# A change to a kernel

A Trainium2 kernel in raw Bass. Each change is traced through the code before it is run; then its result is given, and at the end why.

## The kernel

This version passes the check below. Parts that the changes do not touch are left out, as marked.

~~~python
from contextlib import ExitStack
import numpy as np
import concourse.bass as bass
from concourse import mybir
F32 = mybir.dt.float32
BF16 = mybir.dt.bfloat16
U32 = mybir.dt.uint32
I32 = mybir.dt.int32
ALU = mybir.AluOpType
ACT = mybir.ActivationFunctionType
AX = mybir.AxisListType
P = 128
# ... lines 13 to 18 left out
E = 8
# ... lines 20 to 27 left out
PARTS3 = 2
TOKENS3 = B * S // PARTS3
TILES = 2 * NT // PARTS3 + E - 1
PLACES3 = TOKENS3 + P
SLOTS3 = PARTS3 * E * PLACES3 + P
ALL3 = PARTS3 * TILES
# ... lines 34 to 49 left out
SPILL_SLOTS = {1: (1, 0), 6: (1, 1), 22: (2, 0), 30: (2, 1), 46: (3, 0), 54: (3, 1)}
# ... lines 51 to 84 left out
VECTOR_WHOLE = words(" ".join([
# ... lines 86 to 89 left out
    GATES.format("g0."), TILE_STEPS.format("t0.") if PARTS3 == 2 else "", GATES.format("g1."), TILE_STEPS.format(f"t{PARTS3 - 1}.")]))
SCALAR_WHOLE = words("s1.exp vk.t vk.w g0.exp g1.exp")
GPSIMD_WHOLE = words("two eps mhalf half heads ones onesb zeros bf " + " ".join(f"{w}.gt {w}.lt {w}.sgn {w}.d {w}.w" for w in ("up", "dn")) + " ids vp0 vp1 ids1a ids1b")
# ... lines 93 to 122 left out
class Steps:
    def __init__(self, sem, engine, chunk_steps, whole_steps):
        self.sems = [sem(f"{engine}_chunk{c}") for c in range(B)] + [sem(f"{engine}_whole")]
# ... lines 126 to 137 left out
    at, ramp = [0] * B, -LEAD
# ... lines 139 to 147 left out
def build_program(nc, args, out):
    ctx = ExitStack()
    with ctx:
        def sb(name, shape, dt=F32):
            return ctx.enter_context(nc.sbuf_tensor(name, shape, dt))
        def sem(name):
            return ctx.enter_context(nc.semaphore(name))
        V = Steps(sem, "vector", VECTOR_STEPS, VECTOR_WHOLE)
        A = Steps(sem, "scalar", SCALAR_STEPS, SCALAR_WHOLE)
        PO = Steps(sem, "gpsimd", GPSIMD_STEPS, GPSIMD_WHOLE)
        T = Steps(sem, "tensor", TENSOR_STEPS, TENSOR_WHOLE)
        vec, act, pool, pe, sp = nc.vector, nc.scalar, nc.gpsimd, nc.tensor, nc.sync
# ... lines 160 to 165 left out
        def view(base, at, shape, dt=F32, parts=P):
# ... lines 167 to 205 left out
                self.bn6, self.mv = sb(f"bn6_{c}", [P, CT, 6]), sb(f"mv{c}", [P, CT, 2])
                self.A, self.B = 2 * c, 2 * c + 1
        lanes = [Lane(c) for c in range(B)]
        slot_at = [lanes[s // 2].big + 2048 * (s % 2) for s in range(NB)]
        OQ = [view(arena, slot_at[s], [R, S], BF16) for s in range(NB)]
        OK = [view(arena, slot_at[s] + 1024, [R, S], BF16) for s in range(NB)]
        operands = [view(arena, lanes[c].big, [2, 2 * R * S], BF16) for c in range(2)]
        max_at = [lanes[0].big + 4096, lanes[1].big + 4096, 0, LANE]
        MQK = [view(arena, max_at[s], [2 * S], BF16) for s in range(NB)]
        MQ = [view(arena, max_at[s], [S], BF16) for s in range(NB)]
        MK = [view(arena, max_at[s] + 256, [S], BF16) for s in range(NB)]
        PB = view(arena, lanes[2].big, [2, R, S])
        VP = view(VPAD, 0, [UNITS, CT, R * 32]).rearrange("p u j (r d) -> p u j r d", r=R)
        W1E = view(VPAD, 0, [E, 512])
        W2E = view(VPAD, 4096, [E, 4, D])
        WE3 = view(VPAD, 0, [E * 768])
        x3 = [view(arena, lanes[0].tiles + ROW3 * i, [ROW3]) for i in range(NTILE)]
        xT3 = [view(arena, lanes[0].tiles + ROW3 * NTILE + P * i, [P]) for i in range(4)]
        gate3, h3 = ([view(arena, lanes[1].tiles + n + 256 * i, [256]) for i in range(4)] for n in (0, 1024))
        hT3 = [view(arena, lanes[2].tiles + 256 * i, [256]) for i in range(4)]
        y3 = [view(arena, lanes[3].tiles + D * i, [D]) for i in range(NTILE)]
        w_in, w_out0, w_fc = view(W0, 0, [5 * D]), view(W0, 640, [D]), view(W0, 768, [512])
        w_pr, w_up, w_dn = view(W0, 1280, [4, D]), view(W0, 1792, [512]), view(W0, 2304, [4, D])
        win, wout2, wout, wout1 = view(W0, 0, [P]), view(W0, 128, [D]), view(W0, 1024, [NJ, D]), view(W0, 2048, [D], parts=64)
        w2qkv, w2p = view(W0, 2816, [3 * D]), view(W0, 3200, [D])
        w3qkv, w3o = view(W0, 2176, [3 * D]), view(W0, 2560, [D])
        over_w, under_w = view(VPAD, 0, [2, 512]), view(VPAD, 1024, [2, 512])
        oT = view(arena, lanes[3].big + 512, [S])
        s1w, s2w = view(arena, lanes[0].tail, [512]), view(arena, lanes[1].tail, [4, D])
        eb2 = [view(arena, lanes[2 + e // 4].tail + D * (e % 4), [D]) for e in range(E)]
        masks = ("causal_kq", "causal_qk", "alibi_kq", "alibi_qk", "tri")
        cst = {n: view(VPAD, 2048 + P * i, [P]) for i, n in enumerate(masks)}
        cst["ident"], cst["headmean"] = sb("c_ident", [P, P])[:], sb("c_headmean", [P, P])[:]
        bf = {n: sb("b_" + n, [P, P], BF16) for n in ("ident",) + masks}
        ident = cst["ident"]
        rank, slopes, qscale2 = sb("rank", [P, E]), sb("slopes", [P, H]), sb("qscale2", [P, 1])
        ones, onesb = sb("ones", [P, P]), sb("onesb", [P, P], BF16)
        half, mhalf, two, eps32 = (sb(n, [P, CT if n in ("half", "mhalf") else 1]) for n in ("half", "mhalf", "two", "eps32"))
        zeros = sb("zeros", [P, ROW3])
        n1, n2 = sb("n1", [P, 1]), sb("n2", [P, 1])
        wqkv1, wo1 = sb("wqkv1", [P, 3, D]), sb("wo1", [P, D])
        wsum, thr = sb("wsum", [P, 2]), sb("thr", [P, 4])
        negm, nmp = sb("negm", [P, 2, R, CT]), sb("nmp", [P, 2, R, CT], BF16)
        mT, rden = sb("mT", [32, NB, P], BF16), sb("rden", [P, R * CT])
        rw1, sb1, sb2, eb1 = sb("rw1", [P, E]), sb("sb1", [P, 4]), sb("sb2", [P, D]), sb("eb1", [P, E, 4])
        LG, M1, M2, G2 = (sb(n, [P, NT, E]) for n in ("LG", "M1", "M2", "G2"))
        mk, mk2, slot, kept = (sb(n, [P, NT]) for n in ("mk", "mk2", "slot", "kept"))
        M1b, slot_row = sb("M1b", [P, NT, E], BF16), sb("slot_row", [P, E])
        scatter_to, token_rows = sb("scatter_to", [P, 2, NT], U32), sb("token_rows", [P, 2, NT])
        share = sb("share", [P, 2, NT])
        b2q, b2v, b2p = sb("b2q", [P, 2]), sb("b2v", [P, D]), sb("b2p", [P, D])
        binr = sb("binr", [P, 1])
        cw1, cb1, cw2 = (sb(n, [P, NJ]) for n in ("cw1", "cb1", "cw2"))
        cb2, cb2w, bout = sb("cb2", [64, 1]), sb("cb2w", [64, P]), sb("bout", [P, D])
        b3o, tr3, q3, vkc = sb("b3o", [P, D]), sb("tr3", [P, 2]), sb("q3", [P, 1]), sb("vkc", [P, 1])
        of_head, vks, turned_wq, vkw = sb("of_head", [P, H]), sb("vks", [P, H]), sb("turned_wq", [P, D]), sb("vkw", [P, H])
        vvr, vv9, void_score = sb("vvr", [P, D]), sb("vv9", [P, H, HD + 1]), sb("void_score", [P, NT, H])
        void_at, void_p = sb("void_at", [P, 2, R, CT]), sb("void_p", [P, 2, CT, R])
        void_add, total = sb("void_add", [P, 2, CT, R, HD + 1]), sb("total", [P, CT * R, HD + 1])
        rw3, lng = sb("rw3", [P, E]), sb("lng", [P, 2])
        steps3, upto, tile3 = sb("steps3", [P, 16]), sb("upto", [P, E, E]), sb("tile3", [P, 1 + PARTS3, TILES])
        base3, share3, place3 = sb("base3", [P, 2 * PARTS3, E]), sb("share3", [P, 2, NT]), sb("place3", [P, 2, NT])
        to3, name3 = sb("to3", [P, 2, NT], U32), sb("name3", [P, NTILE], U32)
        need, passed, weigh = sb("need", [P, E]), sb("passed", [P, E]), sb("weigh", [P, E])
        counts, expert, begin = sb("counts", [P, E, 16]), sb("expert", [P, TILES]), sb("begin", [P, TILES])
        ahead, own3 = sb("ahead", [P, TILES, E]), sb("own3", [P, TILES, E])
        expert_at, row_at = sb("expert_at", [P, PARTS3 * TILES], I32), sb("row_at", [P, PARTS3 * TILES], I32)
        tail_at = sb("tail_at", [P, PARTS3 * E], I32)
        slots_x = nc.dram_tensor("slots_x", (SLOTS, ROW), F32, kind="Internal").ap()
        slots3 = nc.dram_tensor("slots3", (SLOTS3, ROW3), F32, kind="Internal").ap()
        rows_y = nc.dram_tensor("rows_y", (2 * B * S, D), F32, kind="Internal").ap()
        score_q = nc.dram_tensor("score_q", (B, 3, HD, H, S), BF16, kind="Internal").ap()
        score_k = nc.dram_tensor("score_k", (B, HD, 3, H, S), BF16, kind="Internal").ap()
        max_parts = nc.dram_tensor("max_parts", (2, B, 4, HD, H, 2, S), BF16, kind="Internal").ap()
        fixed_rows = nc.dram_tensor("fixed_rows", (2, NLIN + 2, 2, R, S), BF16, kind="Internal").ap()
        rows16 = nc.dram_tensor("rows16", (2, NLIN + 2, S), BF16, kind="Internal").ap()
        max_rows16 = nc.dram_tensor("max_rows16", (3, 8, S), BF16, kind="Internal").ap()
        out_tiles = out.rearrange("b (j p) d -> p (b j) d", p=P)
        x_in = [sem(f"x_in{c}") for c in range(B)]
        const_in, ident_in, mask_in, win_in, fc_in = (sem(n) for n in ("const_in", "ident_in", "mask_in", "win_in", "fc_in"))
# ... lines 286 to 292 stand in the diff
            sem(n) for n in ("copied3", "gated3", "stored3", "silu3", "hidden3", "named3"))
        found3 = [sem(f"found3_{c}") for c in range(B)]
        zeroed, cast16, shared_in, bias_in = (
            sem(n) for n in ("zeroed", "cast16", "shared_in", "bias_in"))
        rows_in, blanked = [sem(f"rows_in{c}") for c in range(2)], [sem(f"blanked{c}") for c in range(2)]
        max_spilled, score_spilled = [sem(f"max_spilled{c}") for c in range(B)], [sem(f"score_spilled{c}") for c in range(B)]
        max_in = [sem(f"max_in{s}") for s in range(NB)]
        score_in = [sem(f"score_in{s}") for s in range(NB)]
        image_rows, blank_rows = sem("image_rows"), sem("blank_rows")
        max_row = [sem(f"max_row{s}") for s in range(NB)]
        ring_filled, ring_free, scored, exped = (sem(n) for n in ("ring_filled", "ring_free", "scored", "exped"))
        valued, evacuated, max_high, max_low, inverted = (
            sem(n) for n in ("valued", "evacuated", "max_high", "max_low", "inverted"))
        void_low, void_max, void_sum, void_exp, void_part, void_added = (
            sem(n) for n in ("void_low", "void_max", "void_sum", "void_exp", "void_part", "void_added"))
        token_in = sem("token_in")
        scattered, gathered = [sem(f"scattered{n}") for n in range(3)], [sem(f"gathered{c}") for c in range(B)]
        expert_x, returned, expert_w = [sem(f"expert_x{k}") for k in range(B)], [sem(f"returned{k}") for k in range(B)], sem("expert_w")
        out_done = sem("out_done")
        ATT = [dict(causal=True, kq="causal_kq", qk="causal_qk", lin=False, slope=False, void=False),
               dict(causal=False, kq="alibi_kq", qk=None, lin=True, slope=True, void=False),
               dict(causal=False, kq=None, qk=None, lin=False, slope=False, void=True)]
        def max_job(t):
            return t + LEAD if t + LEAD < JOBS else None
        def turned_unit(t):
            n = t + LEAD - 9
            return n // 8 if n >= 0 and n % 8 == 0 and n // 8 < UNITS else None
        def exp_job(t):
            return t if 0 <= t < JOBS else None
        def value_block(t):
            return t // 2 - 1 if t % 2 == 1 and 0 <= t // 2 - 1 < UNITS * CT else None
        def output_unit(t):
            return (t - 13) // 8 if t >= 13 and (t - 13) % 8 == 0 else None
        def slots():
            return range(-LEAD, JOBS + 6)
        ring_use, ring_freed, score_use = {}, [], {}
        uses_of_scores = freed = 0
        for a in range(3):
            for t in slots():
                job, turned, ex, done = max_job(t), turned_unit(t), exp_job(t), output_unit(t)
                if job is not None:
                    ring_use[a, "max", job] = len(ring_freed)
                    ring_freed.append((ring_free, freed + 1))
                    freed += 1
                if ex is not None:
                    score_use[a, ex] = uses_of_scores
                    uses_of_scores += 2
                if turned is not None:
                    ring_use[a, "turned", turned] = len(ring_freed)
                    freed += 1
                    ring_freed.append((ring_free, freed))
                if done is not None:
                    ring_use[a, "output", done] = len(ring_freed)
                    freed += 1
                    ring_freed.append((ring_free, freed))
        def scores_of_unit(a, u):
            return score_use[a, 8 * u + 7] + 2
        def slope(g, r):
            return float(2.0 ** (-0.5 * (g * R + r + 1)))
        def key_rows(a):
            return NCOMBO + (NLIN if ATT[a]["lin"] else 0)
        def sync_program():
            def load(s, dst, src):
                sp.dma_start(dst, src).then_inc(s, 16)
            def maxima_load(a, u):
                s, which = u % NB, 1 if ATT[a]["lin"] else 0
                c, heads = u // G, slice(u % G * R, u % G * R + R)
                if u % G == 0:
                    sp.wait_ge(max_spilled[c], 16 * 3 * (a + 1))
                sp.dma_start(MQK[s], max_parts[which, c, :, :, heads].rearrange("j d r n q -> r (j d) (n q)")).then_inc(max_in[s], 16)
            def score_load(a, u):
                s, c, heads = u % NB, u // G, slice(u % G * R, u % G * R + R)
                if u % G == 0:
                    sp.wait_ge(score_spilled[c], 16 * 4 * (a + 1))
                if u >= NB:
                    sp.wait_ge(scored, scores_of_unit(a, u - NB))
                sp.dma_start(OQ[s][0:NCOMBO].rearrange("p r q -> p (r q)"),
                             score_q[c, :, :, heads].rearrange("i d r q -> (i d) (r q)").unsqueeze(1).broadcast_to([3 * HD, 3, R * S])
                             ).then_inc(score_in[s], 16)
                sp.dma_start(OK[s][0:NCOMBO].rearrange("p r q -> p (r q)"),
                             score_k[c, :, :, heads].rearrange("d j r q -> (d j) (r q)").unsqueeze(0).broadcast_to([3, 3 * HD, R * S])
                             ).then_inc(score_in[s], 16)
            def attention(a):
                for t in range(JOBS):
                    if t in SPILL_SLOTS or t % 8 == 0 and t // 8 + 3 < UNITS:
                        sp.wait_ge(scored, score_use[a, t] + 1)
                    if t in SPILL_SLOTS:
                        c, part = SPILL_SLOTS[t]
                        (max_spills, score_spills)[part](c, f"p{a + 1}", a)
                    if t % 8 == 0 and t // 8 + 3 < UNITS:
                        maxima_load(a, t // 8 + 3)
                        score_load(a, t // 8 + 3)
            def constant_rows(a, c):
                n = NLIN + 2 if ATT[a]["lin"] else 2
                sp.wait_ge(blanked[c], a + 1)
                load(rows_in[c], operands[c][NCOMBO:NCOMBO + n], fixed_rows[1 if ATT[a]["lin"] else 0, 0:n].rearrange("x n r q -> x (n r q)"
                                                                                                              ).unsqueeze(1).broadcast_to([n, 2, 2 * R * S]))
            def max_spills(c, tag, a):
                sp.wait_ge(*V.at(c, tag + ".mid"))
                for j, (q, k) in enumerate(((0, 3), (0, 4), (1, 3))):
                    sp.dma_start(max_parts[1 if ATT[a]["lin"] else 0, c, j].rearrange("d h n q -> (d h) n q"),
                                 lanes[c].pieces[:, q:k + 1:k - q]).then_inc(max_spilled[c], 16)
            def score_spills(c, tag, a):
                sp.wait_ge(*V.at(c, tag + ".low"))
                for i in range(3):
                    sp.dma_start(score_k[c, :, i], lanes[c].parts[:, 1, i]).then_inc(score_spilled[c], 16)
                sp.dma_start(score_q[c].rearrange("i d h q -> (d h) i q"), lanes[c].parts[:, 0]).then_inc(score_spilled[c], 16)
            def spills_and_first_loads(a, tag):
                max_spills(0, tag, a)
                constant_rows(a, 0)
                maxima_load(a, 0)
                score_spills(0, tag, a)
                maxima_load(a, 1)
                score_load(a, 0)
                score_load(a, 1)
                constant_rows(a, 1)
                maxima_load(a, 2)
                score_load(a, 2)
            for c in range(B):
                load(x_in[c], lanes[c].X, args["x"][c].rearrange("(j p) d -> p j d", p=P))
            load(tern_in, w_up, args["L0_ffn_w_up"])
            load(tern_in, w_dn, args["L0_ffn_w_down"].rearrange("(f p) d -> p f d", p=P))
            load(l0_in, cst["headmean"], args["c_headmean"])
            load(fc_in, n2[:], args["L0_attn_norm2_w"])
            load(fc_in, w_fc, args["L0_attn_fc_w"])
            load(l0_in, w_out0, args["L0_attn_out_proj_w"])
            load(l0_in, w_pr, args["L0_attn_proj_w"].rearrange("(f p) d -> p f d", p=P))
            for n in masks:
                load(mask_in, cst[n], args["c_" + n])
            load(token_in, token_rows[:], args["c_token_rows"])
            for t, n in ((rank, "c_rank"), (slopes, "c_slopes"), (qscale2, "c_qscale2")):
                load(const_in, t[:], args[n])
            for i, n in enumerate(("q_heads", "k_heads", "v_heads")):
                load(l1_in, wqkv1[:, i], args["L1_attn_" + n])
            load(l1_in, wo1[:], args["L1_attn_output_proj"])
            load(moe_in, rw1[:], args["L1_ffn_router_w"])
            load(moe_in, sb1[:], args["L1_ffn_sb1"])
            load(moe_in, sb2[:], args["L1_ffn_sb2"].unsqueeze(0).broadcast_to([P, D]))
            load(moe_in, eb1[:], args["L1_ffn_b1"].rearrange("e p f -> p e f"))
            load(l2_in, b2q[:], args["L2_attn_b_qk"])
            load(l2_in, b2v[:], args["L2_attn_b_v"].unsqueeze(0).broadcast_to([P, D]))
            load(l2_in, b2p[:], args["L2_attn_b_proj"].unsqueeze(0).broadcast_to([P, D]))
            for t, n in ((binr, "bin_"), (cw1, "W1"), (cb1, "b1"), (cw2, "W2"), (cb2, "b2")):
                load(l2_in, t[:], args["L2_ffn_" + n])
            load(l2_in, bout[:], args["L2_ffn_bout"].unsqueeze(0).broadcast_to([P, D]))
            load(l3_in, b3o[:], args["L3_attn_b_out"].unsqueeze(0).broadcast_to([P, D]))
            load(l3_in, tr3[:], args["L3_attn_trace_tf"])
            load(l3_in, vkc[:], args["L3_attn_void_k"])
            load(l3_in, rw3[:], args["L3_ffn_router_w"])
            load(l3_in, lng[:], args["L3_ffn_ln"])
            for t, n in ((steps3, "c_steps"), (upto, "c_upto"), (tile3, "c_tiles"), (base3, "c_base")):
                load(route3_in, t[:], args[n])
            load(l3_in, of_head[:], args["c_heads"])
            load(l3_in, vvr[:], args["L3_attn_void_v"].unsqueeze(0).broadcast_to([P, D]))
            sp.wait_ge(cast16, 48)
            load(blank_rows, fixed_rows.rearrange("w x n r q -> (w x) (n r q)"),
                 max_rows16[2:3].rearrange("w x q -> w (x q)").broadcast_to([2 * (NLIN + 2), 2 * R * S]))
            for c in range(B):
                load(image_rows, max_parts[0, c, 3].rearrange("d h n q -> d (h n) q"), max_rows16[2].unsqueeze(1).broadcast_to([8, 2 * H, S]))
                for n in range(2):
                    load(image_rows, max_parts[1, c, 3, :, :, n], max_rows16[n].unsqueeze(1).broadcast_to([8, H, S]))
            sp.wait_ge(blank_rows, 16)
            load(image_rows, fixed_rows[0, 0:2, 1], rows16[1, NLIN:].unsqueeze(1).broadcast_to([2, R, S]))
            load(image_rows, fixed_rows[1, 0:NLIN, 0], rows16[0, 0:NLIN].unsqueeze(1).broadcast_to([NLIN, R, S]))
# ... lines 457 to 463 stand in the diff
            attention(0)
            load(shared_in, s1w, args["L1_ffn_sw1"])
            load(shared_in, s2w, args["L1_ffn_sw2"].rearrange("(f p) d -> p f d", p=P))
            for e in range(E):
                load(bias_in, eb2[e], args["L1_ffn_b2"][e:e + 1].broadcast_to([P, D]))
            for c in range(B):
                sp.wait_ge(*T.at(c, "p1.tr"))
            load(l2w_in, w2qkv, args["L2_attn_W_qkv"])
            load(l2w_in, w2p, args["L2_attn_W_proj"])
            load(l2w_in, win, args["L2_ffn_Win"])
            load(l2w_in, wout2, args["L2_ffn_Wout_rep"])
            load(l2w_in, wout1, args["L2_ffn_Wout"])
            load(l3w_in, w3qkv, args["L3_attn_w_qkv"])
            load(l3w_in, w3o, args["L3_attn_w_out"])
            sp.wait_ge(valued, UNITS * CT)
            load(expert_w, W1E, args["L1_ffn_w1"].rearrange("e d f -> d e f"))
            load(expert_w, W2E, args["L1_ffn_w2"].rearrange("e (f p) d -> p e f d", p=P))
            for k in range(B):
                sp.wait_ge(returned[k], 16 * 2 * ET)
            for c in range(B):
                for n in range(2):
                    load(gathered[c], lanes[c].found[:, n], rows_y.rearrange("(n c j p) d -> n c p j d", n=2, c=B, p=P)[n, c])
            spills_and_first_loads(1, "p2")
            attention(1)
            spills_and_first_loads(2, "p3")
            attention(2)
            sp.wait_ge(valued, 3 * UNITS * CT)
            we3 = WE3.rearrange("p (e n) -> p e n", e=E)
            load(ffn3_in, we3[:, :, 0:512], args["L3_ffn_gate_up_w"].rearrange("e d f -> d e f"))
            for f in range(2):
                load(ffn3_in, we3[:, :, 512 + f * D:512 + f * D + D], args["L3_ffn_down_w"].rearrange("e (f p) d -> f p e d", p=P)[f])
            def rows_back(part):
                for i in range(NTILE):
                    sp.wait_ge(returned3[i], 16 * (((part + 1) * TILES - 1 - i) // NTILE + 1))
                for c in range(part * B // PARTS3, (part + 1) * B // PARTS3):
                    for n in range(2):
                        load(found3[c], lanes[c].found[:, n], rows_y.rearrange("(n c j p) d -> n c p j d", n=2, c=B, p=P)[n, c])
            def store(c):
                sp.wait_ge(*V.at(c, "e.ln"))
                sp.dma_start(out_tiles[:, c * CT:(c + 1) * CT, :], lanes[c].X).then_inc(out_done, 16)
            for part in range(PARTS3):
                sp.wait_ge(*V.at(WHOLE, f"t{part}.tail"))
# ... lines 506 to 515 stand in the diff
                        sp.wait_ge(hidden3, t - NTILE + 1)
                        sp.wait_ge(named3, t - NTILE + 1)
                    at = nc.values_load(row_at[0:1, t:t + 1], engines=[mybir.EngineType.SP], min_val=0, max_val=SLOTS3 - P,
                                        skip_runtime_bounds_check_because="the row is clamped to the last tile of the table")
                    load(tile_in[t % NTILE], x3[t % NTILE], slots3[bass.ds(at, P)])
                    if t == TILES + NTILE + 3:
                        rows_back(0)
            if PARTS3 == 2:
                store(0)
                store(1)
            rows_back(PARTS3 - 1)
            for c in range((PARTS3 - 1) * 2, B):
                store(c)
            sp.wait_ge(out_done, 16 * B)
        def tensor_program():
            def turn(c, b, src, name):
                for j in range(CT):
                    t = pe.transpose(PS[:, b, j * P:(j + 1) * P], src[:, j, :], ident)
                t.then_inc(*T.did(c, name))
            def product(c, b, w, x, name):
                pe.matmul(bank(b), w, x, start=True, stop=True).then_inc(*T.did(c, name))
            def token_major(c, b, lhs, rhs, nf, name):
                for j in range(CT):
                    for f in range(nf):
                        mm = pe.matmul(PS[:, b, j * D:(j + 1) * D], lhs(f, j), rhs(f), start=(f == 0), stop=(f == nf - 1))
                mm.then_inc(*T.did(c, name))
            def weight_sums():
                pe.wait_ge(*PO.at(WHOLE, "ones"))
                pe.wait_ge(*V.at(WHOLE, "dn.sum"))
                pe.matmul(PS[:, 7, 0:2], ones[:], wsum[:], start=True, stop=True).then_inc(*T.did(WHOLE, "sums"))
            def turned_input(c, tag, done):
                pe.wait_ge(*V.at(c, done))
                turn(c, lanes[c].A, lanes[c].X, tag + ".tr")
            def projections(c, tag, wq, wk):
                L = lanes[c]
                pe.wait_ge(*A.at(c, tag + ".xT"))
                product(c, L.B, wq, L.xT, tag + ".q")
                product(c, L.A, wk, L.xT, tag + ".k")
            def value_projection(c, tag, wv):
                L = lanes[c]
                pe.wait_ge(*A.at(c, tag + ".q"))
                token_major(c, L.B, lambda f, j: L.xT[:, j * P:(j + 1) * P], lambda f: wv, 1, tag + ".v")
            def turned_output(c, tag, a):
                pe.wait_ge(*ring_freed[ring_use[a, "output", UNITS - 1]])
                turn(c, lanes[c].A, lanes[c].O, tag + ".tr")
            def out_projection(c, tag, w):
                L = lanes[c]
                pe.wait_ge(*A.at(c, tag + ".xT"))
                token_major(c, L.B, lambda f, j: L.xT[:, j * P:(j + 1) * P], lambda f: w, 1, tag + ".out")
            def layer0(slot):
                pe.wait_ge(ident_in, 16)
                for step, c in taken(LAYER0_TENSOR, LAYER0_TENSOR_TURNS):
                    if step == "slot":
                        slot(c)
                        continue
                    L = lanes[c]
                    if step == "tr":
                        pe.wait_ge(*V.at(c, "m.xn"))
                        turn(c, L.A, L.xn, "m.tr")
                    elif step == "k":
                        if c == 0:
                            pe.wait_ge(*V.at(WHOLE, "win"))
                        if c == 3:
                            pe.wait_ge(*V.at(WHOLE, "th"))
                        pe.wait_ge(*A.at(c, "m.xT"))
                        product(c, L.B, w_in[:, D:2 * D], L.xT, "m.k")
                    elif step == "a":
                        product(c, L.A, w_in[:, 3 * D:4 * D], L.xT, "m.a")
                    elif step == "g":
                        if c == 0:
                            weight_sums()
                        pe.wait_ge(*A.at(c, "m.k"))
                        product(c, L.B, w_in[:, 4 * D:5 * D], L.xT, "m.g")
                    elif step == "v":
                        pe.wait_ge(*A.at(c, "m.a"))
                        product(c, L.A, w_in[:, 2 * D:3 * D], L.xT, "m.v")
                    elif step == "q":
                        pe.wait_ge(*A.at(c, "m.g"))
                        product(c, L.B, w_in[:, 0:D], L.xT, "m.q")
                    elif step == "hm":
# ... lines 596 to 888 left out
            def places3(g):
# ... lines 890 to 893 left out
                for j in range(0 if PARTS3 == 2 else tiles.start):
# ... lines 895 to 900 left out
                counted = tiles if PARTS3 == 2 else range(g * NT)
# ... lines 902 to 904 left out
            def experts3():
# ... lines 906 to 909 left out
                pe.wait_ge(*V.at(WHOLE, f"t{PARTS3 - 1}.row"))
                experts = {0: expert_of(0)}
                for beat in range(ALL3 + 3):
                    if 1 <= beat <= ALL3:
# ... lines 914 to 917 left out
                        pe.matmul(bank(2 * (t % 4) + 1), xT3[t % 4], WE3[:, bass.ds(experts[t] * 768, 512)], start=True, stop=True
# ... lines 919 to 927 left out
                    if beat >= 3:
                        t = beat - 3
                        pe.wait_ge(gated3, t + 1)
                        for f in range(2):
                            mm = pe.matmul(PS[:, 2 * (t % 4), 384:512], hT3[t % 4][:, f * P:(f + 1) * P],
                                           WE3[:, bass.ds(experts[t] * 768 + 512 + f * D, D)], start=(f == 0), stop=(f == 1))
# ... lines 934 to 959 left out
        def scalar_program():
# ... lines 961 to 966 left out
            def operand(c, tag, n, scale, bias):
                L, part = lanes[c], "qk"[n]
                b = (L.B, L.A)[n]
                act.wait_ge(*T.at(c, f"{tag}.{part}"))
                act.activation(L.parts[:, n, 0, :], bank(b), ACT.Identity, scale=scale, bias=bias)
                act.activation(L.pair[:, n, :], bank(b), ACT.Identity, scale=scale, bias=bias).then_inc(*A.did(c, f"{tag}.{part}"))
# ... lines 973 to 1166 left out
        def vector_program():
# ... lines 1168 to 1560 left out
            def out_and_route3():
                for step, c in taken(OUT3_VECTOR, OUT3_VECTOR_TURNS):
# ... lines 1563 to 1580 left out
                    elif c % 2:
                        gates3(c // 2)
                        if PARTS3 == 2:
# ... lines 1584 to 1596 left out
            def gates3(g):
# ... lines 1598 to 1631 left out
                vec.tensor_tensor(rest2, pos, base3[:, g if PARTS3 == 2 else 0].unsqueeze(1).broadcast_to([P, n, E]), ALU.add).then_inc(*V.did(WHOLE, tag + "at"))
# ... lines 1633 to 1639 left out
                vec.tensor_copy(to3[:, :, j0:j0 + n], place3[:, :, j0:j0 + n]).then_inc(*V.did(WHOLE, tag + "to"))
            def tiles3(part):
                tag, own = f"t{part}.", slice(part * TILES, (part + 1) * TILES)
                count = PS[:, lanes[2 * part + 1 if PARTS3 == 2 else 3].A, NT // 2 * E:NT // 2 * E + E]
                every = [P, TILES, E]
                vec.tensor_tensor(tail_at[:, part * E:(part + 1) * E], count, base3[:, part], ALU.add).then_inc(*V.did(WHOLE, tag + "tail"))
# ... lines 1646 to 1652 left out
                vec.tensor_reduce(passed[:], ahead[:, 0:E], AX.X, ALU.add).then_inc(*V.did(WHOLE, tag + "to"))
# ... lines 1654 to 1660 left out
                vec.scalar_tensor_tensor(weigh[:], need[:], -float(P), base3[:, PARTS3 + part], ALU.mult, ALU.add).then_inc(*V.did(WHOLE, tag + "w"))
# ... lines 1662 to 1666 left out
                vec.tensor_tensor(begin[:], begin[:], tile3[:, 1 + part], ALU.add).then_inc(*V.did(WHOLE, tag + "at"))
                vec.wait_ge(*V.at(WHOLE, tag + "at"))
                vec.tensor_scalar(row_at[:, own], begin[:], float(SLOTS3 - P), None, ALU.min).then_inc(*V.did(WHOLE, tag + "row"))
# ... lines 1670 to 1682 left out
            def experts3():
                for beat in range(ALL3 + 3):
# ... lines 1685 to 1703 left out
                    if PARTS3 == 2 and beat in END_BEATS:
                        end_step(*END_BEATS[beat])
                left = range((PARTS3 - 1) * 2, B)
# ... lines 1707 to 1730 left out
            if PARTS3 == 1:
                tiles3(0)
            experts3()
        def gpsimd_program():
# ... lines 1735 to 1759 left out
            def start():
# ... lines 1761 to 1769 left out
                pool.memset(zeros[:], 0.0).then_inc(*PO.did(WHOLE, "zeros"))
# ... lines 1771 to 1832 left out
            def scatter():
# ... lines 1834 to 1836 left out
                for j in range(NT):
                    pool.indirect_dma_start(slots_x, bass.IndirectOffsetOnAxis(ap=scatter_to[:, 0, j:j + 1], axis=0),
                                            X[:, j, :], None, bounds_check=SLOTS - 1, oob_is_err=False).then_inc(scattered[j // (NT // 2)], 16)
                pool.wait_ge(*V.at(WHOLE, "c1.to"))
                for h, half_tiles in enumerate((slice(0, NT // 2), slice(NT // 2, NT))):
# ... lines 1842 to 1844 left out
                    for j in range(half_tiles.start, half_tiles.stop):
                        pool.indirect_dma_start(slots_x, bass.IndirectOffsetOnAxis(ap=scatter_to[:, 1, j:j + 1], axis=0),
                                                X[:, j, :], None, bounds_check=SLOTS - 1, oob_is_err=False).then_inc(scattered[2], 16)
            def experts1():
                for r in range(2):
# ... lines 1850 to 1853 left out
                    for k in range(B):
                        pool.wait_ge(*PO.at(k, f"x{r}.id"))
                        pool.wait_ge(*V.at(k, f"x{r}.y4"))
                        for j in range(ET):
                            pool.indirect_dma_start(rows_y, bass.IndirectOffsetOnAxis(ap=lanes[k].back[:, r, j:j + 1], axis=0),
# ... lines 1859 to 1897 left out
            def scatter3(g):
# ... lines 1899 to 1901 left out
                for c in (2 * g, 2 * g + 1):
# ... lines 1903 to 1905 left out
                    for j in range(CT):
                        for n in range(2):
                            pool.indirect_dma_start(slots3, bass.IndirectOffsetOnAxis(ap=to3[:, n, c * CT + j:c * CT + j + 1], axis=0),
                                                    lanes[c].rows[:, n, j, :], None, bounds_check=SLOTS3 - 1, oob_is_err=False).then_inc(scattered3[g], 16)
            def experts3():
                for t in range(ALL3):
                    i = t % NTILE
                    if PARTS3 == 2 and t in END_TILES:
# ... lines 1914 to 1920 left out
                    pool.indirect_dma_start(rows_y, bass.IndirectOffsetOnAxis(ap=name3[:, i:i + 1], axis=0), y3[i], None,
                                            bounds_check=2 * B * S - 1, oob_is_err=False).then_inc(returned3[i], 16)
                for c in range((PARTS3 - 1) * 2, B):
# ... lines 1924 to 1997 left out
def layout(x):
# ... lines 1999 to 2045 left out
    o["c_tiles"] = np.tile(np.stack([np.arange(TILES)] + [P * np.arange(TILES) + part * E * PLACES3 for part in range(PARTS3)])[None], (P, 1, 1)).astype(f)
    base = (PLACES3 * np.arange(PARTS3 * E)).reshape(PARTS3, E)
    skip = np.full((PARTS3, E), PLACES3)
    skip[:, E - 1] += E * PLACES3 * (PARTS3 - 1 - np.arange(PARTS3))
# ... lines 2050 to 2065 left out
    rk, rq = np.zeros((NLIN + 2, S), f), np.zeros((NLIN + 2, S), f)
# ... lines 2067 to 2073 left out
    mr = np.zeros((3, 8, S), f)
# ... lines 2075 to 2094 left out
~~~

## The check

Each version is built for the chip and then run in the instruction-level simulator with its race detector on. The run must end, and the outputs must be finite and agree with the reference within bounds. A version can fail by a data race, a semaphore race, a deadlock, NaN or inf, wrong values, a read of memory that it has not written, or a refusal by the build. The simulator fills memory that was never written with NaN and refuses most reads of bytes that still belong to an earlier tile. The race detector takes semaphore waits and drains, with what follows from them, as order. Queue order serves between TensorE's matmuls and transposes, except in the row-tile case below; on another engine it does not order a compute instruction's write after an earlier compute instruction's read, whatever the distance. It also counts as data races, when nothing orders them, two engines on one PSUM bank and 32-partition quadrant, reads included; two matmuls from different row tiles of one tiling mode into one bank and quadrant; and two Pool instructions in which different Q7 cores both read or both write the same 16 partitions, the cores being counted from each operand's start partition. A wait on an engine's compute instruction covers its earlier compute instructions. Most reads of SBUF or PSUM bytes last written under another tensor's name are refused, padding included.

## Change 1, to the kernel above

~~~diff
--- before.py
+++ after.py
@@ -286,7 +286,7 @@
         l0_in, tern_in, l1_in, moe_in = (sem(n) for n in ("l0_in", "tern_in", "l1_in", "moe_in"))
         l2_in, l2w_in, l3_in, l3w_in, ffn3_in, route3_in = (
             sem(n) for n in ("l2_in", "l2w_in", "l3_in", "l3w_in", "ffn3_in", "route3_in"))
-        zeroed3, scattered3 = sem("zeroed3"), [sem(f"scattered3_{g}") for g in range(2)]
+        zeroed3, scattered3 = [sem(f"zeroed3_{part}") for part in range(PARTS3)], [sem(f"scattered3_{g}") for g in range(2)]
         tile_in, returned3 = [sem(f"tile_in{i}") for i in range(NTILE)], [sem(f"returned3_{i}") for i in range(NTILE)]
         turned3, multiplied3, back_turned3, summed3 = (sem(n) for n in ("turned3", "multiplied3", "back_turned3", "summed3"))
         copied3, gated3, stored3, silu3, hidden3, named3 = (
@@ -457,7 +457,7 @@
             load(image_rows, fixed_rows[1, 0:NLIN + 2, 1], rows16[1].unsqueeze(1).broadcast_to([NLIN + 2, R, S]))
             sp.wait_ge(*PO.at(WHOLE, "zeros"))
             load(zeroed, slots_x.rearrange("(p n) d -> p n d", p=P), zeros[:, 0:ROW].unsqueeze(1).broadcast_to([P, SLOTS // P, ROW]))
-            load(zeroed3, slots3[SLOTS3 - P:SLOTS3], zeros[:])
+            load(zeroed3[0], slots3[SLOTS3 - P:SLOTS3], zeros[:])
             load(zeroed, rows_y.rearrange("(p n) d -> p n d", p=P), zeros[:, 0:D].unsqueeze(1).broadcast_to([P, 2 * NT, D]))
             sp.wait_ge(image_rows, 16 * (3 * B + 3))
             spills_and_first_loads(0, "p1")
@@ -506,10 +506,11 @@
                 for e in range(E):
                     at = nc.values_load(tail_at[0:1, part * E + e:part * E + e + 1], engines=[mybir.EngineType.SP], min_val=0, max_val=SLOTS3 - P,
                                         skip_runtime_bounds_check_because="a count is at most the tokens of the part")
-                    load(zeroed3, slots3[bass.ds(at, P)], zeros[:])
+                    load(zeroed3[part], slots3[bass.ds(at, P)], zeros[:])
+            for part in range(PARTS3):
                 for g in range(2 * part // PARTS3, 2 * (part + 1) // PARTS3):
                     sp.wait_ge(scattered3[g], 16 * NT)
-                sp.wait_ge(zeroed3, 16 * (1 + E * (part + 1)))
+                sp.wait_ge(zeroed3[part], 16 * (E + (part == 0)))
                 sp.wait_ge(*V.at(WHOLE, f"t{part}.row"))
                 for t in range(part * TILES, (part + 1) * TILES):
                     if t >= NTILE:
~~~

### Trace

1. The diff, hunk by hunk.
 - Hunk 1 replaces the single semaphore `zeroed3` with a list of `PARTS3` = 2, `zeroed3_0` and `zeroed3_1`.
 - Hunk 2 makes the early zeroing of `slots3[SLOTS3 - P:SLOTS3]` increment `zeroed3[0]`.
 - Hunk 3 makes the eight tail zeroings of each part increment `zeroed3[part]`, closes that loop over parts and opens a second one. The waits on `scattered3`, `zeroed3[part]` and `t{part}.row`, and the tile loads, now follow the zeroing of both parts. The wait becomes `16 * (E + (part == 0))`.

2. Semaphore names. Every printed use of the old name is in the diff: one creation, two kinds of increment and one wait. The list is indexed wherever it is used. One semaphore is added. The printed groups, with a handful for each `NTILE` list, add up to roughly 140, and the Trainium skill's overview gives 256 per NeuronCore. Some code is left out, but growth is one.

3. Counts. `zeroed3[0]` gets 16 from the last-rows load and 8 x 16 = 128 from part 0, which makes 144. The wait for part 0 is 16 * (8 + 1) = 144. `zeroed3[1]` gets 128, and its wait is 16 * 8 = 128. The DMA page warns that DMAs sharing a semaphore can fill an intermediate count out of order. Both waits ask for the full total, so no other set of increments can meet them.

4. Who reads the last P rows? `SLOTS3 - P` = 2 * 8 * `PLACES3`. For part 0 `skip` at expert 7 is `PLACES3` + 8 * `PLACES3`, so an unused tile points at or past 16 * `PLACES3` and is clamped by `ALU.min` to `SLOTS3 - P`. Part 1's unused tiles reach the same rows, yet `zeroed3[1]` does not count that load. Is part 1's read unordered? SP has already passed `zeroed3[0]` >= 144 before part 0's tiles, and a wait on the issuing sequencer precedes all its later DMAs. The read is ordered.

5. Do the earlier zeroings of part 1 touch rows that part 0 reads? Region (part, e) starts at (8 * part + e) * `PLACES3` and is `TOKENS3 + P` long. Tail `at` = base + count, with count <= `TOKENS3`, so `at + P` stays inside its own region. Part 0, e = 0 begins at 0 and part 1, e = 0 at 8 * `PLACES3`. Part 1, e = 7 ends at most at 16 * `PLACES3`, which is where the last rows begin. Part 0's used tiles stay within regions 0 to 7. The writes and reads are disjoint.

6. Zeroing against scatter. The scattered rows of a part lie below its counts, the zeroed ones from the count on. Part 1's scatter may now run beside its tail writes, as part 0's could before, but the bytes differ. Part 1's tiles still wait for `scattered3[1]` >= `16 * NT`: two chunks x `CT` x 2 DMAs = 4 `CT` = `NT` increments of 16.

7. Registers read from SBUF. `tail_at` columns 0 to 7 are read after `t0.tail` and columns 8 to 15 after `t1.tail`, each written by the vector instruction carrying that step. `row_at` is read after `t{part}.row`. SP meets `t0.row` after `t1.tail`; the value is lower, so it passes at once. The number of `values_load` calls is unchanged.

8. Deadlock: SP now needs `t1.tail` before it loads tile 0. Does `t1.tail` need a tile? `gates3(c // 2)` and the part's tiles belong to `out_and_route3`, while `experts3()` comes at the end of `vector_program`. On PE `experts3` starts with `pe.wait_ge(*V.at(WHOLE, f"t{PARTS3 - 1}.row"))`, so no expert matmul could precede `t1.tail` in the old order either. The places matmuls for group 1 must therefore stand before it. `hidden3` and `named3` are waited only from `t >= NTILE`, after the tile loads have begun. The pool and scalar interiors are left out, but no printed line makes routing wait on `tile_in` or `zeroed3`. No printed cycle exists.

9. Buffer reuse. `x3` is filled later than before, so earlier users of that arena gain time. The source `zeros` is written once before `PO` `zeros`, and SP waited on that. `rows_back(0)` at `t == TILES + NTILE + 3` still falls in part 1 and its own waits are unchanged.

10. Weighing. No certain fault emerges. The riskiest new access is part 1's read of the final zero rows, closed by SP's earlier wait for 144 on `zeroed3[0]`. The riskiest new wait is `t1.tail` before tile 0, closed by the vector and PE order. The forecast is a pass, with a small remainder for unprinted uses.

Verdict before the run: it passes the check (chance of passing: 93 in 100).

### Result

The version passed the check. It also gave the right result on a Trainium2 chip.

## Why change 1 passed

A near version failed with a semaphore race:

~~~text
SemaphoreRace: SP (I-673) waits for semaphore $139 zeroed3 >= 144, which can be met by SP (I-549) (incremented it to 32), SP (I-557) (incremented it to 48), SP (I-565) (incremented it to 64), SP (I-573) (incremented it to 80), SP (I-581) (incremented it to 96), SP (I-589) (incremented it to 112), SP (I-597) (incremented it to 128), SP (I-605) (incremented it to 144) and also by SP (I-614) (incremented it to 160), SP (I-622) (incremented it to 176), SP (I-630) (incremented it to 192), SP (I-638) (incremented it to 208), SP (I-646) (incremented it to 224), SP (I-654) (incremented it to 240), SP (I-662) (incremented it to 256), SP (I-670) (incremented it to 272): on hardware the wait may pass a [cut]
~~~

From that version to this one:

~~~diff
--- before.py
+++ after.py
@@ -287,5 +287,5 @@
         l2_in, l2w_in, l3_in, l3w_in, ffn3_in, route3_in = (
             sem(n) for n in ("l2_in", "l2w_in", "l3_in", "l3w_in", "ffn3_in", "route3_in"))
-        zeroed3, scattered3 = sem("zeroed3"), [sem(f"scattered3_{g}") for g in range(2)]
+        zeroed3, scattered3 = [sem(f"zeroed3_{part}") for part in range(PARTS3)], [sem(f"scattered3_{g}") for g in range(2)]
         tile_in, returned3 = [sem(f"tile_in{i}") for i in range(NTILE)], [sem(f"returned3_{i}") for i in range(NTILE)]
         turned3, multiplied3, back_turned3, summed3 = (sem(n) for n in ("turned3", "multiplied3", "back_turned3", "summed3"))
@@ -458,5 +458,5 @@
             sp.wait_ge(*PO.at(WHOLE, "zeros"))
             load(zeroed, slots_x.rearrange("(p n) d -> p n d", p=P), zeros[:, 0:ROW].unsqueeze(1).broadcast_to([P, SLOTS // P, ROW]))
-            load(zeroed3, slots3[SLOTS3 - P:SLOTS3], zeros[:])
+            load(zeroed3[0], slots3[SLOTS3 - P:SLOTS3], zeros[:])
             load(zeroed, rows_y.rearrange("(p n) d -> p n d", p=P), zeros[:, 0:D].unsqueeze(1).broadcast_to([P, 2 * NT, D]))
             sp.wait_ge(image_rows, 16 * (3 * B + 3))
@@ -507,9 +507,9 @@
                     at = nc.values_load(tail_at[0:1, part * E + e:part * E + e + 1], engines=[mybir.EngineType.SP], min_val=0, max_val=SLOTS3 - P,
                                         skip_runtime_bounds_check_because="a count is at most the tokens of the part")
-                    load(zeroed3, slots3[bass.ds(at, P)], zeros[:])
+                    load(zeroed3[part], slots3[bass.ds(at, P)], zeros[:])
             for part in range(PARTS3):
                 for g in range(2 * part // PARTS3, 2 * (part + 1) // PARTS3):
                     sp.wait_ge(scattered3[g], 16 * NT)
-                sp.wait_ge(zeroed3, 16 * (1 + E * (part + 1)))
+                sp.wait_ge(zeroed3[part], 16 * (E + (part == 0)))
                 sp.wait_ge(*V.at(WHOLE, f"t{part}.row"))
                 for t in range(part * TILES, (part + 1) * TILES):
~~~

The delicate point is the zeroing count once all sixteen tail DMAs are issued before the first part's wait. With one semaphore, `sp.wait_ge(zeroed3, 16 * (1 + E * (part + 1)))` asks for 144 for part 0, while increments up to 16 + 16 * 16 = 272 (the last-rows load and sixteen tail loads) have already been issued. The near version's message says exactly this: the wait for 144 can be met by the increments of I-549 to I-605 and also by those of I-614 to I-670.

The rule is in the message and in the DMA page of the Trainium skill: DMAs in flight on one semaphore can fill an intermediate count before an earlier one has landed.

Here `load(zeroed3[part], slots3[bass.ds(at, P)], zeros[:])` splits the counts. `zeroed3[0]` ends at 16 + 128 = 144 and `zeroed3[1]` at 128, and `16 * (E + (part == 0))` asks for those full totals, so every increment must have arrived. The kernel before the change was safe with one semaphore because part 1's tail loads were issued only after SP had passed the wait for 144.

Part 1's tiles can read the last P rows, zeroed under `zeroed3[0]`; SP has passed that wait before it issues them.

The trace in hindsight. The forecast was right. Step 3 decided it: both waits ask for the full total of their own semaphore, 144 and 128, and it cites the shared-semaphore warning that the near version's message bears out. Step 4 closes the cross-part read of the last rows, step 5 the overlap of regions. Step 2's "roughly 140" is an estimate with list sizes left out, and the build's acceptance settles it. Step 8 rested on unprinted Pool, scalar and routing lines for the absence of a cycle; the completed run settles that doubt. Step 6 took the scattered rows to lie below each count without the index code; the race-free run supports it in the simulator, and the chip result was also right.

To carry over. When DMA issues are moved ahead of a wait on a semaphore they share, check whether the wait still asks for everything issued on it so far; if it has become an intermediate count, later DMAs that are not ordered after the ones it counts can meet it.
